# A change to a kernel

A Trainium2 kernel in raw Bass. Each change is traced through the code before it is run; then its result is given, and at the end why.

## The inputs

From the reference program:

~~~python
kernel_name = 'mk_vit_tower_cls_d1_tok_img768_r4_34872f'
~~~

The reference program's inputs, by name, type and shape:

~~~text
x: float32 [32, 3, 84, 84]
cls_tok: float32 [1, 1, 192]
L0_tok_conv_w: float32 [192, 3, 16, 16]
L0_tok_conv_b: float32 [192]
L0_tok_pos_table: float32 [1024, 192]
L0_attn_in_proj_w: float32 [16, 768, 192]
L0_attn_conv_w: float32 [16, 384, 1, 4]
L0_attn_conv_b: float32 [16, 384]
L0_attn_x_proj_w: float32 [16, 80, 384]
L0_attn_dt_proj_w: float32 [16, 384, 48]
L0_attn_dt_proj_b: float32 [16, 384]
L0_attn_A_log: float32 [16, 384, 16]
L0_attn_D: float32 [16, 384]
L0_attn_out_proj_w: float32 [16, 192, 384]
L0_attn_norm_w: float32 [16, 192]
L0_attn_final_norm_w: float32 [192]
L0_ffn_gate_w: float32 [8, 192]
L0_ffn_w13: float32 [8, 1024, 192]
L0_ffn_w2: float32 [8, 192, 512]
L0_ffn_norm_w: float32 [8, 192]
~~~

## The kernel

This version passes the check below. Parts that the changes do not touch are left out, as marked.

~~~python
import concourse.bass as bass
from concourse import mybir
from contextlib import ExitStack
NB, SEQ, D = 32, 26, 192
NTOK = NB * SEQ
TT = 104
NT = NTOK // TT
HB = NB // 2
HT = HB * SEQ
HNT = HT // TT
KP, KC = 128, 6
DC, DP = 2, 96
NL, I, NS, R, K = 16, 384, 16, 48, 4
IC = I // 128
XR = 96
BC0, NBC = 64, 2 * NS
UNITS = NS * IC
TPAD = K - 1 + SEQ
# ... lines 19 to 30 stand in the diff
ACT = mybir.ActivationFunctionType
AX = mybir.AxisListType
def embed_program(nc, a, h0, xres, eps5):
    with ExitStack() as ctx:
        def sb(name, shape, dt=fp32):
            return ctx.enter_context(nc.sbuf_tensor(name, shape, dt))
        def sem(name):
            return ctx.enter_context(nc.semaphore(name))
# ... lines 39 to 46 left out
        patch_in = [sem(f"patch_in{i}") for i in range(KC)]
        w_in, b_in = sem("w_in"), sem("b_in")
        eps_set = sem("eps_set")
        bias_ready, emb_ready, emb_taken = sem("bias_ready"), sem("emb_ready"), sem("emb_taken")
        stat_ready, mv_ready, ln_ready, rstd_ready, x_ready = (
            sem("stat_ready"), sem("mv_ready"), sem("ln_ready"), sem("rstd_ready"), sem("x_ready"))
        with nc.Block() as block:
            @block.sync
            def _(sp):
                sp.dma_start(wconv[:], a["wconv"]).then_inc(w_in, 16)
                for c in range(KC):
                    sp.dma_start(patches[:, c, :], a["patches"][:, c, :]).then_inc(patch_in[c], 16)
                sp.dma_start(posb[:], a["posb"]).then_inc(b_in, 16)
                sp.dma_start(cbias[:], a["cbias"]).then_inc(b_in, 16)
            @block.tensor
            def _(pe):
# ... lines 63 to 65 left out
                for j in range(NT):
                    if j >= 2:
                        pe.wait_ge(emb_taken, j - 1)
                    for c in range(KC):
                        mm = nc.tensor.matmul(ps[j % 2][:TT, :D], patches[:, c, j * TT:(j + 1) * TT],
# ... lines 71 to 73 left out
            def _(dve):
# ... lines 75 to 87 left out
                for j in range(NT):
                    nc.vector.tensor_scalar(xres[:, j, :], h0[:, j, :], mv[:, j, 0:1], rstd[:, j:j + 1],
                                            ALU.subtract, ALU.mult).then_inc(x_ready, 1)
            @block.scalar
            def _(act):
# ... lines 93 to 95 left out
                nc.scalar.activation(rstd[:], mv[:, :, 1], ACT.Ln, bias=eps5[:TT, 0:1]).then_inc(ln_ready, 1)
                act.wait_ge(ln_ready, 1)
                nc.scalar.activation(rstd[:], rstd[:], ACT.Exp, scale=-0.5).then_inc(rstd_ready, 1)
def mamba_program(nc, a, xres, eps5, ident):
    with ExitStack() as ctx:
        def sb(name, shape, dt=fp32):
            return ctx.enter_context(nc.sbuf_tensor(name, shape, dt))
        def sem(name):
            return ctx.enter_context(nc.semaphore(name))
        win = sb("win", [DP, DC, 2 * I])
        nw = sb("nw", [DP, DC])
        chan = sb("chan", [128, IC, K + 2])
        cdiag = sb("cdiag", [128, IC, K, 128])
        wxp = sb("wxp", [128, IC, XR])
        wdt = sb("wdt", [R, I])
        wout = sb("wout", [128, IC, D])
        dskip = sb("dskip", [128, IC])
# ... lines 113 to 119 stand in the diff
        rrms = sb("rrms", [TT, HNT])
        xn = sb("xn", [TT, HNT, D])
        hT = sb("hT", [DP, DC, HT])
        upad = sb("upad", [128, IC, HB, TPAD])
        uc = sb("uc", [128, IC, HT])
        zraw = sb("zraw", [128, IC, HT])
# ... lines 126 to 134 stand in the diff
        dt = [sb(f"dt{h}", [128, IC, HT]) for h in range(2)]
        dtu = [sb(f"dtu{h}", [128, IC, HT]) for h in range(2)]
        parts = [sb(f"parts{h}", [XR, HT], bf16) for h in range(2)]
# ... lines 138 to 156 stand in the diff
        sums_copied, y_ready = sem("sums_copied"), sem("y_ready")
# ... lines 158 to 172 stand in the diff
                def load_pre(l):
                    for dst, src in ((win, "win"), (nw, "nw"), (chan, "chan"), (wxp, "wxp"), (wdt, "wdt")):
                        s = a[src]
                        sp.dma_start(dst[:], s[bass.ds(l, 1)].rearrange(
                            "o p a b -> p (o a) b" if len(s.shape) == 4 else "o p a -> p (o a)")
                        ).then_inc(pre_in, 16)
                def load_post(l):
                    sp.dma_start(wout[:], a["wout"][bass.ds(l, 1)].rearrange("o p a b -> p (o a) b")
                                 ).then_inc(post_in, 16)
                    sp.dma_start(dskip[:], a["dskip"][bass.ds(l, 1)].rearrange("o p a -> p (o a)")
                                 ).then_inc(post_in, 16)
                def load_alog(l):
                    sp.dma_start(alog[:], a["alog"][bass.ds(l, 1)].rearrange("o p a -> p (o a)")
# ... lines 186 to 197 stand in the diff
                load_alog(0)
                load_post(0)
                layer(0, True, False)
                with sp.Fori(1, NL - 1) as l:
                    layer(l, False, False)
                layer(NL - 1, False, True)
# ... lines 204 to 240 stand in the diff
                for slot in range(UNITS):
                    pre(0, slot, 0)
                for h in range(2):
                    step(0, h, h == 0, False)
                with pool.Fori(1, NL - 1) as l:
                    for h in range(2):
                        step(l, h, False, False)
                for h in range(2):
# ... lines 249 to 262 stand in the diff
                            nc.scalar.activation(sq[:], xres[:, o * HNT + j, :], ACT.Square,
                                                 accum_out=ssq[:, j:j + 1]).then_inc(sq_done, 1)
                            act.wait_ge(sq_done, p * HNT + j + 1)
                        nc.scalar.activation(rrms[:], ssq[:], ACT.Ln, bias=eps5[:TT, 0:1], scale=1.0 / D
                                             ).then_inc(rms_ln, 1)
                        act.wait_ge(rms_ln, p + 1)
# ... lines 269 to 339 stand in the diff
                            act.wait_ge(exp_done, k * UNITS)
                        nc.scalar.activation(nega[:], alog[:], ACT.Exp).then_inc(nega_exp, 1)
                        act.wait_ge(nega_exp, l + 1)
                        nc.scalar.mul(nega[:], nega[:], -1.0).then_inc(nega_ready, 1)
# ... lines 344 to 365 stand in the diff
                    for h in range(2):
# ... lines 367 to 373 stand in the diff
                    if slot == 11:
                        dve.wait_ge(rms_ready, p + 1)
# ... lines 376 to 477 stand in the diff
                for h in range(2):
                    step(0, h, h == 0, False)
                with dve.Fori(1, NL - 1) as l:
                    for h in range(2):
                        step(l, h, False, False)
                for h in range(2):
                    step(NL - 1, h, False, h == 1)
                for i in range(IC):
                    finish_y(2 * NL, 1, i, NL * 32)
                for i in range(2):
# ... lines 488 to 593 stand in the diff
                for slot in range(UNITS):
                    pre(0, slot, 0, IC * K)
# ... lines 596 to 606 left out
def gating_program(nc, a, h0, xres, eps5, ident, xl, zT, cw, cws):
    with ExitStack() as ctx:
        def sb(name, shape, dt=fp32):
            return ctx.enter_context(nc.sbuf_tensor(name, shape, dt))
        def sem(name):
            return ctx.enter_context(nc.semaphore(name))
# ... lines 613 to 630 left out
        pb = [ctx.enter_context(nc.psum_tensor(f"pg{i}", [128, 512], fp32)) for i in range(6)]
# ... lines 632 to 642 left out
        with nc.Block() as block:
# ... lines 644 to 682 left out
            def _(pe):
                def transposes(src, ready, full, copied):
                    for b in range(2 * DC):
# ... lines 686 to 689 left out
                        for jj in range(HNT):
                            mm = nc.tensor.transpose(pb[b][:DP, jj * TT:(jj + 1) * TT],
# ... lines 692 to 767 left out
        def sb(name, shape, dt=fp32):
            return ctx.enter_context(nc.sbuf_tensor(name, shape, dt))
        def sem(name):
            return ctx.enter_context(nc.semaphore(name))
# ... lines 772 to 778 left out
        pb = [ctx.enter_context(nc.psum_tensor(f"px{i}", [128, 512], fp32)) for i in range(8)]
# ... lines 780 to 884 left out
def build(nc, a, out):
    with ExitStack() as ctx:
        def sb(name, shape):
            return ctx.enter_context(nc.sbuf_tensor(name, shape, fp32))
# ... lines 889 to 891 left out
        ident = sb("ident", [128, 128])
# ... lines 893 to 904 left out
def kernel(**inputs):
# ... lines 906 to 910 left out
    rows = lambda t, p: t.reshape(t.shape[0], t.shape[1] // p, p, *t.shape[2:]).swapaxes(1, 2)
# ... lines 912 to 924 left out
    wxp = np.zeros((NL, I, XR), np.float32)
    wxp[:, :, :R] = xp[:, :, :R]
    wxp[:, :, BC0:] = xp[:, :, R:]
    chan = np.concatenate([f("L0_attn_conv_w").reshape(NL, I, K), f("L0_attn_conv_b")[:, :, None],
                           f("L0_attn_dt_proj_b")[:, :, None]], 2)
    ident = np.eye(128, dtype=np.float32)
    arrays = {
# ... lines 932 to 934 left out
        "ident": ident, "id3": np.tile(np.eye(NBC, dtype=np.float32), (3, 1)),
# ... lines 936 to 948 left out
    maps, a = {}, {}
# ... lines 950 to 955 stand in the diff
    return r.results[0]["out_0"]
~~~

## The check

Each version is built for the chip and then run in the instruction-level simulator with its race detector on. The run must end, and the outputs must be finite and agree with the reference within bounds. A version can fail by a data race, a semaphore race, a deadlock, NaN or inf, wrong values, a read of memory that it has not written, or a refusal by the build. The simulator fills memory that was never written with NaN and refuses most reads of bytes that still belong to an earlier tile.

## Change 1, to the kernel above

~~~diff
--- before.py
+++ after.py
@@ -19,12 +19,12 @@
 E, FF, CAP = 8, 512, 260
 FC = FF // 128
 LN_SLACK = 1.3e-7
-R_DBU, R_H, R_HC, R_DA = 6, 3, 4, 2
-NPRE = 31
-NPOST = 2 + IC
+R_DBU, R_H, R_HC = 3, 2, 2
+R_DA = 2
+NQ, QS = 4, NS // 4
+J_TR, J_U, J_CONV, J_XP, J_DT, J_Z, NPRE = 0, 2, 5, 8, 9, 12, 15
+O_Y, O_OUT, NPOST = 0, 3, 5
 NSH = NPRE + NPOST
-O_Y, O_OUT = 0, IC
-J_TR, J_U, J_Z0, J_CONV, J_Z1, J_XP, J_DT, J_B = 0, 2, 5, 6, 9, 11, 12, 15
 fp32 = mybir.dt.float32
 bf16 = mybir.dt.bfloat16
 ALU = mybir.AluOpType
@@ -113,7 +113,7 @@
         alog = sb("alog", [128, IC * NS])
         nega = sb("nega", [128, IC * NS])
         id3 = sb("id3", [XR, NBC])
-        sel = sb("sel", [XR, NBC, 128], bf16)
+        sel = sb("sel", [XR, NS, 128], bf16)
         one, third = sb("one", [128, 1]), sb("third", [128, 1])
         sq = sb("sq", [TT, D])
         ssq = sb("ssq", [TT, HNT])
@@ -126,9 +126,9 @@
         gA = sb("gA", [128, IC, HT])
         gB = sb("gB", [128, IC, HT])
         gC = sb("gC", [128, IC, HT])
-        gD = sb("gD", [128, IC, HT])
         gZ = sb("gZ", [128, IC, HT])
         dtr = sb("dtr", [R, HT])
+        brow = sb("brow", [NS, HT])
         resid = sb("resid", [XR, HT])
         u = [sb(f"u{h}", [128, IC, HT]) for h in range(2)]
         zs = [sb(f"zs{h}", [128, IC, HT]) for h in range(2)]
@@ -138,19 +138,19 @@
         sums = sb("sums", [TT, IC, HNT * 128])
         y = sb("y", [128, IC, HT])
         ball = sb("ball", [128, NS, HT])
-        dbu = sb("dbu", [128, R_DBU, HT])
-        hst = sb("hst", [128, R_H, HT])
-        hc = sb("hc", [128, R_HC, HT])
+        dbu = sb("dbu", [128, R_DBU, IC, HT])
+        hst = sb("hst", [128, R_H, IC, HT])
+        hc = sb("hc", [128, R_HC, IC, HT])
         pb = [ctx.enter_context(nc.psum_tensor(f"pm{i}", [128, 512], fp32)) for i in range(8)]
         yacc = pb[0:3]
-        cbank = pb[3:5]
-        dab = pb[5:7]
-        shared = pb[7]
+        cbank = pb[3]
+        dab = pb[4:6]
+        shared = pb[6:8]
         zeroed = sem("zeroed")
         pre_in, post_in, alog_in, id3_in = sem("pre_in"), sem("post_in"), sem("alog_in"), sem("id3_in")
         sel_ready, nega_exp, nega_ready = sem("sel_ready"), sem("nega_exp"), sem("nega_ready")
         diag_ready = sem("diag_ready")
-        sh_full, sh_free = sem("sh_full"), sem("sh_free")
+        sh_full, sh_free = sem("sh_full"), [sem("sh_free0"), sem("sh_free1")]
         exp_done, m1_done, scan_done, c_ready, m2_done, reduce_done = (
             sem("exp_done"), sem("m1_done"), sem("scan_done"), sem("c_ready"), sem("m2_done"),
             sem("reduce_done"))
@@ -158,15 +158,26 @@
         sq_done, rms_ln, rms_ready, xn_ready = sem("sq_done"), sem("rms_ln"), sem("rms_ready"), sem("xn_ready")
         uclamp, uexp, uln, usig, u_ready = sem("uclamp"), sem("uexp"), sem("uln"), sem("usig"), sem("u_ready")
         zclamp, zexp, zln, zsig, z_ready = sem("zclamp"), sem("zexp"), sem("zln"), sem("zsig"), sem("z_ready")
-        bc_hi, bc_r1, bc_mid, parts_ready = sem("bc_hi"), sem("bc_r1"), sem("bc_mid"), sem("parts_ready")
+        bc_hi, bc_mid, parts_ready = sem("bc_hi"), sem("bc_mid"), sem("parts_ready")
+        b_saved = sem("b_saved")
+        b_in = [sem(f"b_in{q}") for q in range(NQ)]
         dclamp, dexp, dln, dpoly = sem("dclamp"), sem("dexp"), sem("dln"), sem("dpoly")
         dpoly4, dpoly3 = sem("dpoly4"), sem("dpoly3")
         dt_ready, dtu_ready = sem("dt_ready"), sem("dtu_ready")
-        CREDIT = 6
+        CREDIT = R_DBU * IC
+        def first_of(x):
+            return isinstance(x, int) and x == 0
         def pre_tile(p, j):
-            return j if isinstance(p, int) and p == 0 else p * NSH - NPOST + j
+            if first_of(p):
+                return j % 2, j // 2, j
+            return (j - NPOST) % 2, p * (NSH // 2) + (j - NPOST) // 2, p * NSH + (j - NPOST)
         def post_tile(k, i):
-            return k * NSH - NPOST + (0 if isinstance(k, int) and k == 2 * NL else NPRE) + i
+            i = i - NPOST + (0 if isinstance(k, int) and k == 2 * NL else NPRE)
+            return i % 2, k * (NSH // 2) + i // 2, k * NSH + i
+        def wait_full(engine, tile):
+            engine.wait_ge(sh_full, tile[2] + 1)
+        def wait_taken(engine, tile):
+            engine.wait_ge(sh_free[tile[0]], tile[1] + 1)
         with nc.Block() as block:
             @block.sync
             def _(sp):
@@ -186,12 +197,13 @@
                                  ).then_inc(alog_in, 16)
                 def layer(l, first, last):
                     if not first:
-                        sp.wait_ge(sh_full, post_tile(2 * l, O_OUT + 1) + 1)
+                        sp.wait_ge(sh_full, post_tile(2 * l, O_OUT + 1)[2] + 1)
                         load_post(l)
                     if not last:
                         sp.wait_ge(nega_ready, l + 1)
                         load_alog(l + 1)
-                        sp.wait_ge(sh_free, pre_tile(2 * l + 1, J_DT + IC - 1) + 1)
+                    if not last:
+                        wait_taken(sp, pre_tile(l * 2 + 1, J_Z + IC - 1))
                         load_pre(l + 1)
                 sp.dma_start(id3[:], a["id3"]).then_inc(id3_in, 16)
                 load_pre(0)
@@ -204,37 +216,42 @@
             @block.gpsimd
             def _(pool):
                 def pre(p, slot, o):
-                    if slot in (22, 23, 24):
-                        i = slot - 22
+                    if slot in (24, 26, 28):
+                        i = (slot - 24) // 2
                         pool.wait_ge(usig, p * IC + i + 1)
                         nc.gpsimd.tensor_tensor(u[o][:, i, :], uc[:, i, :], gA[:, i, :], ALU.mult
                                                 ).then_inc(u_ready, 1)
-                    if slot in (27, 28, 29):
-                        i = slot - 27
+                    if slot in (38, 39, 40):
+                        i = slot - 38
+                        pool.wait_ge(dpoly4, p * IC + i + 1)
+                        nc.gpsimd.tensor_tensor(gC[:, i, :], gC[:, i, :], gA[:, i, :], ALU.mult
+                                                ).then_inc(dpoly3, 1)
+                    if slot in (42, 43, 44):
+                        i = slot - 42
+                        pool.wait_ge(dt_ready, p * IC + i + 1)
+                        nc.gpsimd.tensor_tensor(dtu[o][:, i, :], dt[o][:, i, :], u[o][:, i, :], ALU.mult
+                                                ).then_inc(dtu_ready, 1)
+                    if slot in (45, 46, 47):
+                        i = slot - 45
                         pool.wait_ge(zsig, p * IC + i + 1)
                         nc.gpsimd.tensor_tensor(zs[o][:, i, :], zraw[:, i, :], gZ[:, i, :], ALU.mult
                                                 ).then_inc(z_ready, 1)
-                    if slot in (33, 34, 35):
-                        i = slot - 33
-                        pool.wait_ge(dpoly4, p * IC + i + 1)
-                        nc.gpsimd.tensor_tensor(gC[:, i, :], gC[:, i, :], gA[:, i, :], ALU.mult
-                                                ).then_inc(dpoly3, 1)
-                    if slot in (39, 40, 41):
-                        i = slot - 39
-                        pool.wait_ge(dt_ready, p * IC + i + 1)
-                        nc.gpsimd.tensor_tensor(dtu[o][:, i, :], dt[o][:, i, :], u[o][:, i, :], ALU.mult
-                                                ).then_inc(dtu_ready, 1)
+                def times_b(k, h, n):
+                    if n == 0:
+                        pool.wait_ge(dtu_ready, k * IC + IC)
+                    if n % QS == 0:
+                        pool.wait_ge(b_in[n // QS], k * 16 + 16)
+                    pool.wait_ge(scan_done, k * UNITS + (n + 1) * IC)
+                    nc.gpsimd.tensor_tensor(
+                        dbu[:, n % R_DBU, :, :], dtu[h][:],
+                        ball[:, n, :].rearrange("q (o t) -> q o t", o=1).to_broadcast([128, IC, HT]),
+                        ALU.mult).then_inc(m1_done, 1)
                 def step(l, h, first, last):
                     k = l * 2 + h
                     for v in range(UNITS):
                         n, i = divmod(v, IC)
-                        if v == 0:
-                            pool.wait_ge(dtu_ready, k * IC + IC)
                         if i == 0:
-                            pool.wait_ge(sh_free, pre_tile(k, J_B + n) + 1)
-                        pool.wait_ge(scan_done, k * UNITS + v - R_DBU + 1 + CREDIT)
-                        nc.gpsimd.tensor_tensor(dbu[:, v % R_DBU, :], dtu[h][:, i, :], ball[:, n, :],
-                                                ALU.mult).then_inc(m1_done, 1)
+                            times_b(k, h, n)
                         if not last:
                             pre(k + 1, v, 1 - h)
                 nc.gpsimd.memset(upad[:], 0.0).then_inc(zeroed, 1)
@@ -249,14 +266,35 @@
                     step(NL - 1, h, False, h == 1)
             @block.scalar
             def _(act):
-                def diagonals(l):
-                    for i in range(IC):
-                        for t in range(K):
-                            nc.scalar.activation(cdiag[:, i, t, :], ident[:], ACT.Copy,
-                                                 scale=chan[:, i, t:t + 1]).then_inc(diag_ready, 1)
-                def take(p, j, out, view, func=ACT.Identity, **kw):
-                    act.wait_ge(sh_full, pre_tile(p, j) + 1)
-                    return nc.scalar.activation(out, view, func, **kw)
+                def diagonal(i, t):
+                    nc.scalar.activation(cdiag[:, i, t, :], ident[:], ACT.Copy,
+                                         scale=chan[:, i, t:t + 1]).then_inc(diag_ready, 1)
+                def take(tile, out, rows, func=ACT.Identity, **kw):
+                    wait_full(act, tile)
+                    src = shared[tile[0]][rows, :HT]
+                    if len(out.shape) == 3:
+                        src = src.rearrange("q (b t) -> q b t", t=SEQ)
+                    return nc.scalar.activation(out, src, func, **kw)
+                def sigmoid(x, i, p, clamped, exps, lns, done):
+                    act.wait_ge(clamped, p * IC + i + 1)
+                    nc.scalar.activation(x[:, i, :], x[:, i, :], ACT.Exp, scale=-1.0).then_inc(exps, 1)
+                    act.wait_ge(exps, p * IC + i + 1)
+                    nc.scalar.activation(x[:, i, :], x[:, i, :], ACT.Ln, bias=one[:, 0:1]).then_inc(lns, 1)
+                    act.wait_ge(lns, p * IC + i + 1)
+                    nc.scalar.activation(x[:, i, :], x[:, i, :], ACT.Exp, scale=-1.0).then_inc(done, 1)
+                def save_b(p):
+                    if not first_of(p):
+                        for q in range(NQ):
+                            act.wait_ge(b_in[q], p * 16)
+                    act.wait_ge(bc_hi, p * 3 + 2)
+                    act.dma_start(a["brows"], brow[:]).then_inc(b_saved, 16)
+                def spread_b(p, q):
+                    if not first_of(p):
+                        act.wait_ge(m1_done, p * NS + ((q + 1) * QS - NS))
+                    act.wait_ge(b_saved, p * 16 + 16)
+                    act.dma_start(ball[:, q * QS:(q + 1) * QS, :],
+                                  a["brows"][q * QS:(q + 1) * QS, :].rearrange("(o n) t -> o n t", o=1)
+                                  .to_broadcast([128, QS, HT])).then_inc(b_in[q], 16)
                 def pre(p, slot, o):
                     if slot == 10:
                         for j in range(HNT):
@@ -269,71 +307,52 @@
                         nc.scalar.activation(rrms[:], rrms[:], ACT.Exp, scale=-0.5).then_inc(rms_ready, 1)
                     if slot in (13, 14):
                         c = slot - 13
-                        take(p, J_TR + c, hT[:, c, :], shared[:DP, :HT], scale=nw[:, c:c + 1]
-                             ).then_inc(sh_free, 1)
-                    if slot in (15, 16, 17):
-                        i = slot - 15
-                        take(p, J_U + i, upad[:, i, :, K - 1:],
-                             shared[:, :HT].rearrange("q (b t) -> q b t", t=SEQ)).then_inc(sh_free, 1)
-                    if slot in (18, 22, 23):
-                        i = (18, 22, 23).index(slot)
-                        take(p, J_Z0 if i == 0 else J_Z1 + i - 1, zraw[:, i, :], shared[:, :HT]
-                             ).then_inc(sh_free, 1)
-                    if slot in (19, 20, 21):
-                        i = slot - 19
-                        take(p, J_CONV + i, uc[:, i, :], shared[:, :HT], bias=chan[:, i, K:K + 1]
-                             ).then_inc(sh_free, 1)
-                    if slot in (22, 23, 24):
-                        i = slot - 22
-                        act.wait_ge(uclamp, p * IC + i + 1)
-                        nc.scalar.activation(gA[:, i, :], gA[:, i, :], ACT.Exp, scale=-1.0).then_inc(uexp, 1)
-                        act.wait_ge(uexp, p * IC + i + 1)
-                        nc.scalar.activation(gA[:, i, :], gA[:, i, :], ACT.Ln, bias=one[:, 0:1]).then_inc(uln, 1)
-                        act.wait_ge(uln, p * IC + i + 1)
-                        nc.scalar.activation(gA[:, i, :], gA[:, i, :], ACT.Exp, scale=-1.0).then_inc(usig, 1)
-                    if slot in (24, 25, 26):
-                        i = slot - 24
-                        act.wait_ge(zclamp, p * IC + i + 1)
-                        nc.scalar.activation(gZ[:, i, :], gZ[:, i, :], ACT.Exp, scale=-1.0).then_inc(zexp, 1)
-                        act.wait_ge(zexp, p * IC + i + 1)
-                        nc.scalar.activation(gZ[:, i, :], gZ[:, i, :], ACT.Ln, bias=one[:, 0:1]).then_inc(zln, 1)
-                        act.wait_ge(zln, p * IC + i + 1)
-                        nc.scalar.activation(gZ[:, i, :], gZ[:, i, :], ACT.Exp, scale=-1.0).then_inc(zsig, 1)
-                    if slot == 26:
-                        take(p, J_XP, dtr[:], shared[:R, :HT]).then_inc(bc_hi, 1)
-                        nc.scalar.activation(parts[o][0:NBC, :], shared[BC0:XR, :HT], ACT.Identity
-                                             ).then_inc(bc_hi, 1)
-                    if slot in (28, 29, 30):
-                        i = slot - 28
-                        take(p, J_DT + i, uc[:, i, :], shared[:, :HT], bias=chan[:, i, K + 1:K + 2]
-                             ).then_inc(sh_free, 1)
-                    if slot in (31, 32, 33):
-                        i = slot - 31
+                        t = pre_tile(p, J_TR + c)
+                        take(t, hT[:, c, :], slice(0, DP), scale=nw[:, c:c + 1]).then_inc(sh_free[t[0]], 1)
+                    if slot in (16, 17, 18):
+                        i = slot - 16
+                        t = pre_tile(p, J_U + i)
+                        take(t, upad[:, i, :, K - 1:], slice(0, 128)).then_inc(sh_free[t[0]], 1)
+                    if slot in (20, 22, 24):
+                        i = (slot - 20) // 2
+                        t = pre_tile(p, J_CONV + i)
+                        take(t, uc[:, i, :], slice(0, 128), bias=chan[:, i, K:K + 1]).then_inc(sh_free[t[0]], 1)
+                    if slot in (22, 24, 26):
+                        sigmoid(gA, (slot - 22) // 2, p, uclamp, uexp, uln, usig)
+                    if slot == 30:
+                        t = pre_tile(p, J_XP)
+                        take(t, dtr[:], slice(0, R)).then_inc(bc_hi, 1)
+                        if not first_of(p):
+                            act.wait_ge(b_saved, p * 16)
+                        take(t, brow[:], slice(BC0, BC0 + NS)).then_inc(bc_hi, 1)
+                        take(t, parts[o][0:NBC, :], slice(BC0, XR)).then_inc(bc_hi, 1)
+                        save_b(p)
+                    if slot in (36, 37, 38):
+                        spread_b(p, slot - 36)
+                    if slot in (33, 34, 35):
+                        i = slot - 33
+                        t = pre_tile(p, J_DT + i)
+                        take(t, uc[:, i, :], slice(0, 128), bias=chan[:, i, K + 1:K + 2]
+                             ).then_inc(sh_free[t[0]], 1)
+                    if slot in (36, 37, 38):
+                        i = slot - 36
                         act.wait_ge(dclamp, p * IC + i + 1)
                         nc.scalar.activation(gA[:, i, :], gA[:, i, :], ACT.Exp).then_inc(dexp, 1)
                         act.wait_ge(dexp, p * IC + i + 1)
                         nc.scalar.activation(gC[:, i, :], gA[:, i, :], ACT.Identity, bias=third[:, 0:1],
                                              scale=-0.25).then_inc(dpoly4, 1)
                         nc.scalar.activation(gB[:, i, :], gA[:, i, :], ACT.Ln, bias=one[:, 0:1]).then_inc(dln, 1)
-                    if 31 <= slot < 31 + NS:
-                        n = slot - 31
-                        if prev_units is not None:
-                            act.wait_ge(m1_done, prev_units + n * IC + IC)
-                        take(p, J_B + n, ball[:, n, :], shared[:, :HT]).then_inc(sh_free, 1)
-                prev_units = None
-                act.wait_ge(zeroed, 5)
-                act.wait_ge(pre_in, 80)
-                diagonals(0)
-                for slot in range(UNITS):
-                    pre(0, slot, 0)
-                def copy_sums(k):
-                    for i in range(IC):
-                        act.wait_ge(reduce_done, (k - 1) * UNITS + (UNITS - IC + 1) + i)
-                        nc.scalar.copy(sums[:, i, :], yacc[i][:TT, :]).then_inc(sums_copied, 1)
+                    if slot in (39, 40, 41):
+                        i = slot - 39
+                        t = pre_tile(p, J_Z + i)
+                        take(t, zraw[:, i, :], slice(0, 128)).then_inc(sh_free[t[0]], 1)
+                    if slot in (43, 44, 45):
+                        sigmoid(gZ, slot - 43, p, zclamp, zexp, zln, zsig)
+                def copy_sums(k, i):
+                    act.wait_ge(reduce_done, k * NS)
+                    nc.scalar.copy(sums[:, i, :], yacc[i][:TT, :]).then_inc(sums_copied, 1)
                 def step(l, h, first, last):
-                    nonlocal prev_units
                     k = l * 2 + h
-                    prev_units = k * UNITS
                     if h == 0:
                         act.wait_ge(alog_in, l * 16 + 16)
                         if not first:
@@ -344,22 +363,34 @@
                         act.wait_ge(nega_ready, l + 1)
                     for v in range(UNITS):
                         n, i = divmod(v, IC)
-                        if v == 0:
-                            act.wait_ge(dt_ready, k * IC + IC)
+                        if n == 0:
+                            act.wait_ge(dt_ready, k * IC + i + 1)
                         act.wait_ge(scan_done, k * UNITS + v - R_DA + 1 + CREDIT)
                         nc.scalar.activation(
                             dab[v % R_DA][:, :HT].rearrange("q (b t) -> q b t", t=SEQ)[:, :, 1:],
                             dt[h][:, i, :].rearrange("q (b t) -> q b t", t=SEQ)[:, :, 1:],
                             ACT.Exp, scale=nega[:, i * NS + n:i * NS + n + 1]).then_inc(exp_done, 1)
-                        if v == 1 and not first:
-                            copy_sums(k)
+                        if v in (1, 2, 3) and not first:
+                            copy_sums(k, v - 1)
+                        if v == 5:
+                            spread_b(k, NQ - 1)
                         if not last:
-                            if h == 1 and v == 0:
-                                act.wait_ge(pre_in, l * 80 + 160)
-                                diagonals(l + 1)
+                            if h == 1 and 4 <= v < 10:
+                                if v == 4:
+                                    act.wait_ge(pre_in, l * 80 + 160)
+                                for t in range(2):
+                                    diagonal((v - 4) // 2, (v % 2) * 2 + t)
                             if v == 10 and not first:
-                                act.wait_ge(sh_free, post_tile(k, O_OUT + 1) + 1)
+                                wait_taken(act, post_tile(k, O_OUT))
+                                wait_taken(act, post_tile(k, O_OUT + 1))
                             pre(k + 1, v, 1 - h)
+                act.wait_ge(zeroed, 5)
+                act.wait_ge(pre_in, 80)
+                for i in range(IC):
+                    for t in range(K):
+                        diagonal(i, t)
+                for slot in range(UNITS):
+                    pre(0, slot, 0)
                 for h in range(2):
                     step(0, h, h == 0, False)
                 with act.Fori(1, NL - 1) as l:
@@ -367,7 +398,8 @@
                         step(l, h, False, False)
                 for h in range(2):
                     step(NL - 1, h, False, h == 1)
-                copy_sums(2 * NL)
+                for i in range(IC):
+                    copy_sums(2 * NL, i)
             @block.vector
             def _(dve):
                 def pre(p, slot, o):
@@ -376,102 +408,106 @@
                         for j in range(HNT):
                             nc.vector.tensor_scalar(xn[:, j, :], xres[:, o * HNT + j, :], rrms[:, j:j + 1],
                                                     None, ALU.mult).then_inc(xn_ready, 1)
-                    if slot in (20, 21, 22):
-                        i = slot - 20
-                        dve.wait_ge(sh_free, pre_tile(p, J_CONV + i) + 1)
+                    if slot in (21, 23, 25):
+                        i = (slot - 21) // 2
+                        wait_taken(dve, pre_tile(p, J_CONV + i))
                         nc.vector.tensor_scalar(gA[:, i, :], uc[:, i, :], -40.0, None, ALU.max
                                                 ).then_inc(uclamp, 1)
-                    if slot in (23, 24, 25):
-                        i = slot - 23
-                        dve.wait_ge(sh_free, pre_tile(p, J_Z0 if i == 0 else J_Z1 + i - 1) + 1)
-                        nc.vector.tensor_scalar(gZ[:, i, :], zraw[:, i, :], -40.0, None, ALU.max
-                                                ).then_inc(zclamp, 1)
-                    if slot == 26:
-                        dve.wait_ge(bc_hi, p * 2 + 2)
-                        nc.vector.tensor_tensor(resid[NBC:2 * NBC, :], shared[BC0:XR, :HT], parts[o][0:NBC, :],
-                                                ALU.subtract).then_inc(sh_free, 1)
-                    if slot == 27:
-                        dve.wait_ge(sh_free, pre_tile(p, J_XP) + 1)
+                    if slot == 31:
+                        t = pre_tile(p, J_XP)
+                        dve.wait_ge(bc_hi, p * 3 + 3)
+                        nc.vector.tensor_tensor(resid[NBC:2 * NBC, :], shared[t[0]][BC0:XR, :HT],
+                                                parts[o][0:NBC, :], ALU.subtract).then_inc(sh_free[t[0]], 1)
+                    if slot == 32:
+                        wait_taken(dve, pre_tile(p, J_XP))
                         nc.vector.tensor_copy(parts[o][NBC:2 * NBC, :], resid[NBC:2 * NBC, :]).then_inc(bc_mid, 1)
                         dve.wait_ge(bc_mid, p + 1)
                         nc.vector.tensor_tensor(parts[o][2 * NBC:XR, :], resid[NBC:2 * NBC, :],
                                                 parts[o][NBC:2 * NBC, :], ALU.subtract).then_inc(parts_ready, 1)
-                    if slot in (29, 30, 31):
-                        i = slot - 29
-                        dve.wait_ge(sh_free, pre_tile(p, J_DT + i) + 1)
+                    if slot in (34, 35, 36):
+                        i = slot - 34
+                        wait_taken(dve, pre_tile(p, J_DT + i))
                         nc.vector.tensor_scalar(gA[:, i, :], uc[:, i, :], 17.0, None, ALU.min
                                                 ).then_inc(dclamp, 1)
-                    if slot in (35, 36, 37):
-                        i = slot - 35
+                    if slot in (40, 41, 42):
+                        i = slot - 40
                         dve.wait_ge(dpoly3, p * IC + i + 1)
-                        nc.vector.scalar_tensor_tensor(gD[:, i, :], gC[:, i, :], -0.5, gA[:, i, :],
+                        nc.vector.scalar_tensor_tensor(gC[:, i, :], gC[:, i, :], -0.5, gA[:, i, :],
                                                        ALU.add, ALU.mult).then_inc(dpoly, 1)
                         dve.wait_ge(dpoly, (p * IC + i) * 3 + 1)
-                        nc.vector.scalar_tensor_tensor(gD[:, i, :], gD[:, i, :], 1.0, gA[:, i, :],
+                        nc.vector.scalar_tensor_tensor(gC[:, i, :], gC[:, i, :], 1.0, gA[:, i, :],
                                                        ALU.add, ALU.mult).then_inc(dpoly, 1)
                         dve.wait_ge(dpoly, (p * IC + i) * 3 + 2)
                         dve.wait_ge(dln, p * IC + i + 1)
-                        nc.vector.scalar_tensor_tensor(gD[:, i, :], gB[:, i, :], -LN_SLACK, gD[:, i, :],
+                        nc.vector.scalar_tensor_tensor(gC[:, i, :], gB[:, i, :], -LN_SLACK, gC[:, i, :],
                                                        ALU.add, ALU.max).then_inc(dpoly, 1)
                         dve.wait_ge(dpoly, (p * IC + i) * 3 + 3)
-                        nc.vector.tensor_tensor(dt[o][:, i, :], gD[:, i, :], uc[:, i, :], ALU.max
+                        nc.vector.tensor_tensor(dt[o][:, i, :], gC[:, i, :], uc[:, i, :], ALU.max
                                                 ).then_inc(dt_ready, 1)
+                    if slot in (41, 42, 43):
+                        i = slot - 41
+                        wait_taken(dve, pre_tile(p, J_Z + i))
+                        nc.vector.tensor_scalar(gZ[:, i, :], zraw[:, i, :], -40.0, None, ALU.max
+                                                ).then_inc(zclamp, 1)
                 def finish_y(k, o, i, loads):
+                    t = post_tile(k, O_Y + i)
                     if i == 0:
                         dve.wait_ge(post_in, loads)
-                    dve.wait_ge(sh_full, post_tile(k, O_Y + i) + 1)
+                    wait_full(dve, t)
                     nc.vector.scalar_tensor_tensor(y[:, i, :], u[o][:, i, :], dskip[:, i:i + 1],
-                                                   shared[:, :HT], ALU.mult, ALU.add).then_inc(sh_free, 1)
-                    dve.wait_ge(sh_free, post_tile(k, O_Y + i) + 1)
+                                                   shared[t[0]][:, :HT], ALU.mult, ALU.add
+                                                   ).then_inc(sh_free[t[0]], 1)
+                    wait_taken(dve, t)
                     if i == 0:
                         dve.wait_ge(z_ready, k * IC)
                     nc.vector.tensor_tensor(y[:, i, :], y[:, i, :], zs[o][:, i, :], ALU.mult
                                             ).then_inc(y_ready, 1)
                 def add_residual(k, o, i):
-                    dve.wait_ge(sh_full, post_tile(k, O_OUT + i) + 1)
+                    t = post_tile(k, O_OUT + i)
+                    wait_full(dve, t)
                     j = o * HNT + 2 * i
                     nc.vector.tensor_tensor(xres[:, j:j + 2, :], xres[:, j:j + 2, :],
-                                            shared[:TT, :2 * D].rearrange("q (a d) -> q a d", a=2),
-                                            ALU.add).then_inc(sh_free, 1)
-                def times_c(k, h, v):
-                    n, i = divmod(v, IC)
-                    dve.wait_ge(scan_done, k * UNITS + v + 1 + CREDIT)
+                                            shared[t[0]][:TT, :2 * D].rearrange("q (a d) -> q a d", a=2),
+                                            ALU.add).then_inc(sh_free[t[0]], 1)
+                def times_c(k, n):
+                    dve.wait_ge(scan_done, k * UNITS + (n + 1) * IC + CREDIT)
                     dve.wait_ge(c_ready, k * NS + n + 1)
-                    if v >= R_HC or not (isinstance(k, int) and k == 0):
-                        dve.wait_ge(reduce_done, k * UNITS + v - R_HC + 1)
-                    nc.vector.tensor_tensor(hc[:, v % R_HC, :], hst[:, v % R_H, :], cbank[n % 2][:, :HT],
-                                            ALU.mult).then_inc(m2_done, 1)
+                    if n >= R_HC or not first_of(k):
+                        dve.wait_ge(reduce_done, k * NS + n - R_HC + 1)
+                    nc.vector.tensor_tensor(
+                        hc[:, n % R_HC, :, :], hst[:, n % R_H, :, :],
+                        cbank[:, :HT].rearrange("q (o t) -> q o t", o=1).to_broadcast([128, IC, HT]),
+                        ALU.mult).then_inc(m2_done, 1)
                 def step(l, h, first, last):
                     k = l * 2 + h
                     for v in range(UNITS):
                         n, i = divmod(v, IC)
+                        if i == 0:
+                            dve.wait_ge(m1_done, k * NS + n + 1)
+                            if n >= R_H or not first:
+                                dve.wait_ge(m2_done, k * NS + n - R_H + 1)
                         dve.wait_ge(exp_done, k * UNITS + v + 1)
-                        dve.wait_ge(m1_done, k * UNITS + v + 1)
-                        if v == 0 and not first:
-                            dve.wait_ge(m2_done, k * UNITS)
-                        if v >= R_H:
-                            dve.wait_ge(m2_done, k * UNITS + v - R_H + 1)
-                        nc.vector.tensor_tensor_scan(hst[:, v % R_H, :], dab[v % R_DA][:, :HT],
-                                                     dbu[:, v % R_DBU, :], 0.0, ALU.mult, ALU.add
+                        nc.vector.tensor_tensor_scan(hst[:, n % R_H, i, :], dab[v % R_DA][:, :HT],
+                                                     dbu[:, n % R_DBU, i, :], 0.0, ALU.mult, ALU.add
                                                      ).then_inc(scan_done, 1)
-                        if v >= 1:
-                            times_c(k, h, v - 1)
+                        if i == 1 and n >= 1:
+                            times_c(k, n - 1)
                         if v in (3, 4, 5) and not first:
                             finish_y(k, 1 - h, v - 3, l * 32 + 32 * h)
-                        if v in (7, 9) and not first:
-                            add_residual(k, 1 - h, (v - 7) // 2)
+                        if v in (8, 9) and not first:
+                            add_residual(k, 1 - h, v - 8)
                         if not last:
                             pre(k + 1, v, 1 - h)
-                    times_c(k, h, UNITS - 1)
+                    times_c(k, NS - 1)
                 nc.vector.memset(one[:], 1.0).then_inc(zeroed, 1)
                 nc.vector.memset(third[:], 1.0 / 3.0).then_inc(zeroed, 1)
                 for b in dab:
                     nc.vector.memset(b[:], 0.0).then_inc(zeroed, 1)
-                for r in range(R_DBU):
-                    nc.vector.memset(dbu[:, r, 0:1], 0.0).then_inc(scan_done, 1)
+                for r in range(CREDIT):
+                    nc.vector.memset(dbu[:, r // IC, r % IC, 0:1], 0.0).then_inc(scan_done, 1)
                 dve.wait_ge(id3_in, 16)
-                nc.vector.tensor_copy(sel[:], id3[:].rearrange("q (n o) -> q n o", o=1).to_broadcast([XR, NBC, 128])
-                                      ).then_inc(sel_ready, 1)
+                nc.vector.tensor_copy(sel[:], id3[:, NS:].rearrange("q (n o) -> q n o", o=1)
+                                      .to_broadcast([XR, NS, 128])).then_inc(sel_ready, 1)
                 dve.wait_ge(zeroed, 5)
                 for slot in range(UNITS):
                     pre(0, slot, 0)
@@ -488,106 +524,105 @@
                     add_residual(2 * NL, 1, i)
             @block.tensor
             def _(pe):
-                def open_shared(t):
-                    if not (isinstance(t, int) and t == 0):
-                        pe.wait_ge(sh_free, t)
+                def open_shared(tile):
+                    if not first_of(tile[1]):
+                        pe.wait_ge(sh_free[tile[0]], tile[1])
+                    return shared[tile[0]]
                 def pre(p, slot, o, diagonals):
                     if slot in (12, 13):
                         c = slot - 12
-                        open_shared(pre_tile(p, J_TR + c))
+                        bank = open_shared(pre_tile(p, J_TR + c))
                         pe.wait_ge(xn_ready, p * HNT + HNT)
                         for j in range(HNT):
-                            mm = nc.tensor.transpose(shared[:DP, j * TT:(j + 1) * TT],
+                            mm = nc.tensor.transpose(bank[:DP, j * TT:(j + 1) * TT],
                                                      xn[:, j, c * DP:(c + 1) * DP], ident[:TT, :TT])
                         mm.then_inc(sh_full, 1)
-                    if slot in (14, 15, 16, 17, 21, 22):
-                        q = (14, 15, 16, 17, 21, 22).index(slot)
-                        j = J_U + q if q < 4 else J_Z1 + q - 4
-                        open_shared(pre_tile(p, j))
+                    if slot in (14, 15, 16, 35, 36, 37):
+                        q = (14, 15, 16, 35, 36, 37).index(slot)
+                        bank = open_shared(pre_tile(p, J_U + q if q < IC else J_Z + q - IC))
+                        if q == 0:
+                            wait_taken(pe, pre_tile(p, J_TR))
+                            wait_taken(pe, pre_tile(p, J_TR + 1))
                         for c in range(DC):
-                            mm = nc.tensor.matmul(shared[:, :HT], win[:, c, q * 128:(q + 1) * 128], hT[:, c, :],
+                            mm = nc.tensor.matmul(bank[:, :HT], win[:, c, q * 128:(q + 1) * 128], hT[:, c, :],
                                                   start=(c == 0), stop=(c == DC - 1))
                         mm.then_inc(sh_full, 1)
-                    if slot in (18, 19, 20):
-                        i = slot - 18
-                        open_shared(pre_tile(p, J_CONV + i))
+                    if slot in (17, 19, 21):
+                        i = (slot - 17) // 2
+                        bank = open_shared(pre_tile(p, J_CONV + i))
+                        wait_taken(pe, pre_tile(p, J_U + i))
                         if i == 0:
                             pe.wait_ge(diag_ready, diagonals)
                         for t in range(K):
-                            mm = nc.tensor.matmul(shared[:, :HT], cdiag[:, i, t, :], upad[:, i, :, t:t + SEQ],
+                            mm = nc.tensor.matmul(bank[:, :HT], cdiag[:, i, t, :], upad[:, i, :, t:t + SEQ],
                                                   start=(t == 0), stop=(t == K - 1))
                         mm.then_inc(sh_full, 1)
-                    if slot == 25:
-                        open_shared(pre_tile(p, J_XP))
-                        pe.wait_ge(u_ready, p * IC + IC)
+                    if slot == 28:
+                        bank = open_shared(pre_tile(p, J_XP))
                         for i in range(IC):
-                            mm = nc.tensor.matmul(shared[:XR, :HT], wxp[:, i, :], u[o][:, i, :],
+                            pe.wait_ge(u_ready, p * IC + i + 1)
+                            mm = nc.tensor.matmul(bank[:XR, :HT], wxp[:, i, :], u[o][:, i, :],
                                                   start=(i == 0), stop=(i == IC - 1))
                         mm.then_inc(sh_full, 1)
-                    if slot in (27, 28, 29):
-                        i = slot - 27
-                        open_shared(pre_tile(p, J_DT + i))
-                        nc.tensor.matmul(shared[:, :HT], wdt[:, i * 128:(i + 1) * 128], dtr[:],
+                    if slot in (31, 32, 33):
+                        i = slot - 31
+                        bank = open_shared(pre_tile(p, J_DT + i))
+                        if i == 0:
+                            pe.wait_ge(bc_hi, p * 3 + 1)
+                        nc.tensor.matmul(bank[:, :HT], wdt[:, i * 128:(i + 1) * 128], dtr[:],
                                          start=True, stop=True).then_inc(sh_full, 1)
-                    if 30 <= slot < 30 + NS:
-                        n = slot - 30
-                        open_shared(pre_tile(p, J_B + n))
-                        if n == 0:
-                            pe.wait_ge(parts_ready, p + 1)
-                        nc.tensor.matmul(shared[:, :HT], sel[:, n, :], parts[o][:], start=True, stop=True
-                                         ).then_inc(sh_full, 1)
+                def broadcast_c(k, h, n):
+                    if n == 0:
+                        pe.wait_ge(parts_ready, k + 1)
+                    if n >= 1 or not first_of(k):
+                        pe.wait_ge(m2_done, k * NS + n)
+                    nc.tensor.matmul(cbank[:, :HT], sel[:, n, :], parts[h][:], start=True, stop=True
+                                     ).then_inc(c_ready, 1)
+                def reduce(k, n):
+                    pe.wait_ge(m2_done, k * NS + n + 1)
+                    for i in range(IC):
+                        if n == 0 and not first_of(k):
+                            pe.wait_ge(sums_copied, (k - 1) * IC + i + 1)
+                        for j in range(HNT):
+                            mm = nc.tensor.matmul(yacc[i][:TT, j * 128:(j + 1) * 128],
+                                                  hc[:, n % R_HC, i, j * TT:(j + 1) * TT], ident[:],
+                                                  is_transpose=True, start=(n == 0 and j == 0),
+                                                  stop=(n == NS - 1 and j == HNT - 1), skip_group_check=True)
+                    mm.then_inc(reduce_done, 1)
+                def sums_back(k, i):
+                    bank = open_shared(post_tile(k, O_Y + i))
+                    pe.wait_ge(sums_copied, (k - 1) * IC + i + 1)
+                    for j in range(HNT):
+                        mm = nc.tensor.transpose(bank[:, j * TT:(j + 1) * TT],
+                                                 sums[:, i, j * 128:(j + 1) * 128], ident[:TT, :TT])
+                    mm.then_inc(sh_full, 1)
                 def out_projection(k, i):
-                    open_shared(post_tile(k, O_OUT + i))
+                    bank = open_shared(post_tile(k, O_OUT + i))
                     if i == 0:
                         pe.wait_ge(y_ready, k * IC)
                     for jj in range(2):
                         j = 2 * i + jj
                         for c in range(IC):
-                            mm = nc.tensor.matmul(shared[:TT, jj * D:(jj + 1) * D], y[:, c, j * TT:(j + 1) * TT],
+                            mm = nc.tensor.matmul(bank[:TT, jj * D:(jj + 1) * D], y[:, c, j * TT:(j + 1) * TT],
                                                   wout[:, c, :], start=(c == 0), stop=(c == IC - 1))
-                    mm.then_inc(sh_full, 1)
-                def broadcast_c(k, h, n):
-                    if n >= 2:
-                        pe.wait_ge(m2_done, k * UNITS + (n - 1) * IC)
-                    nc.tensor.matmul(cbank[n % 2][:, :HT], sel[:, NS + n, :], parts[h][:], start=True, stop=True
-                                     ).then_inc(c_ready, 1)
-                def reduce(k, v):
-                    n, i = divmod(v, IC)
-                    pe.wait_ge(m2_done, k * UNITS + v + 1)
-                    if n == 0 and not (isinstance(k, int) and k == 0):
-                        pe.wait_ge(sums_copied, (k - 1) * IC + i + 1)
-                    for j in range(HNT):
-                        mm = nc.tensor.matmul(yacc[i][:TT, j * 128:(j + 1) * 128],
-                                              hc[:, v % R_HC, j * TT:(j + 1) * TT], ident[:],
-                                              is_transpose=True, start=(n == 0 and j == 0),
-                                              stop=(n == NS - 1 and j == HNT - 1), skip_group_check=True)
-                    mm.then_inc(reduce_done, 1)
-                def sums_back(k, i):
-                    open_shared(post_tile(k, O_Y + i))
-                    pe.wait_ge(sums_copied, (k - 1) * IC + i + 1)
-                    for j in range(HNT):
-                        mm = nc.tensor.transpose(shared[:, j * TT:(j + 1) * TT],
-                                                 sums[:, i, j * 128:(j + 1) * 128], ident[:TT, :TT])
                     mm.then_inc(sh_full, 1)
                 def step(l, h, first, last):
                     k = l * 2 + h
                     broadcast_c(k, h, 0)
                     for v in range(UNITS):
                         n, i = divmod(v, IC)
-                        if i == 0 and n + 1 < NS:
-                            broadcast_c(k, h, n + 1)
-                        if v in (1, 2, 3) and not first:
-                            sums_back(k, v - 1)
-                        if v in (5, 7) and not first:
-                            out_projection(k, (v - 5) // 2)
+                        if i == 2 and n >= 1:
+                            broadcast_c(k, h, n)
+                            reduce(k, n - 1)
+                        if v in (2, 3, 4) and not first:
+                            sums_back(k, v - 2)
+                        if v in (6, 7) and not first:
+                            out_projection(k, v - 6)
                         if not last:
                             if h == 1 and v == 14:
                                 pe.wait_ge(pre_in, l * 80 + 160)
                             pre(k + 1, v, 1 - h, (l + 1 + h) * IC * K)
-                        if v >= 2:
-                            reduce(k, v - 2)
-                    reduce(k, UNITS - 2)
-                    reduce(k, UNITS - 1)
+                    reduce(k, NS - 1)
                 pe.wait_ge(zeroed, 5)
                 pe.wait_ge(sel_ready, 1)
                 pe.wait_ge(pre_in, 80)
@@ -950,6 +985,7 @@
     for name, v in arrays.items():
         maps[f"in_{name}"] = np.ascontiguousarray(v)
         a[name] = nc.dram_tensor(f"in_{name}", v.shape, fp32, kind="ExternalInput").ap()
+    a["brows"] = nc.dram_tensor("brows", (NS, HT), fp32, kind="Internal").ap()
     out = nc.dram_tensor("out_0", (NB, SEQ, D), fp32, kind="ExternalOutput").ap()
     build(nc, a, out)
     r = run_bass_kernel_spmd(nc, [maps], core_ids=[0])
~~~

### Trace

1. Hunks in order.
 - Constants: rings R_DBU 3, R_H 2, R_HC 2 now count states n (3 channel blocks each); NPRE 15, NPOST 5, NSH 20; new J_ numbers.
 - `sel` halves; `gD` goes; `brow` comes; `dbu`, `hst`, `hc` gain an IC axis.
 - PSUM: yacc 3, cbank 1, dab 2, shared 2 banks. `sh_free` becomes two semaphores; `b_saved`, `b_in[4]` are new; CREDIT 9; tile helpers return (bank, index, number).
 - SP: load_pre waits on J_Z's last tile. Pool: `times_b` per n, moved slots.
 - ACT: `take`, `sigmoid`, `save_b`/`spread_b` (B through DRAM `brows`), split diagonals, copy_sums per i.
 - DVE: gC in place, times_c per n, new slots. PE: two-bank tiles, single cbank, reduce per n. Host: `brows` Internal.

2. Space. HT = 416, a row is 1664 B. dbu +4992, hst +4992, hc +3328, gD -4992, sel -4096, brow +1664: net +5888 B. Summing the printed mamba tensors gives about 184,000 B, and xres, h0 and ident add about 12,800 B: near 196,800 B against about 212,992 B usable by the Trainium skill's SBUF page. The unseen outer allocations cannot be added, but 16 KB remains. PSUM is 3+1+2+2 = 8 banks exactly.

3. Tile numbering. pre(0): T = 0..14. pre(1): 20-5+j = 15..29. post_tile(1,i): 20+10+i = 30..34. pre(2): 35..49. post_tile(2NL,i): 40NL-5+i, following post_tile(2NL-1) ending at 40NL-6. No gap. Bank is T%2 and index is T//2: pre(1), j=0 gives (-5)%2 = 1 and 10-3 = 7, and 15//2 = 7. PE issues post (v 2,3,4,6,7) before pre (v 12 on), so the order matches.

4. Can two engines' increments of `sh_free` be mixed? `open_shared` waits `sh_free[bank] >= T//2`, so tile T of a bank opens only after T-2 was released. Each tile releases once: J_XP only by DVE's `subtract`, others by their one taker. J_XP is read by three ACT takes, then by DVE after `bc_hi >= 3p+3`, so no bank is read by two engines at once. Closed.

5. PE operands without a shared-bank chain. hT: `wait_taken(pe, J_TR)` and `J_TR + 1` at q == 0. upad: `wait_taken(pe, J_U + i)`. dtr: `bc_hi >= 3p+1`, dtr being the first take. u: `u_ready` per i. The first three replace what the single bank used to imply. Closed.

6. win is now read late, at slots 35..37. Does the reload overtake it? `wait_taken(sp, pre_tile(l * 2 + 1, J_Z + IC - 1))` needs the last Z take, hence its matmul and everything earlier on PE (MATMULs complete in program order) and earlier ACT reads of chan and nw (ScalarE strict FIFO). Diagonals for l+1 wait `pre_in >= 80l+160` at v=4 of h=1; v 4..9 cover (i,t) = (0,0..3), (1,0..3), (2,0..3). PE waits `(l+1+h)*12`. Closed.

7. B path. `take(t, brow[:], slice(BC0, BC0 + NS))` writes brow; `bc_hi >= 3p+2` precedes the DMA to brows. `spread_b` waits `b_saved >= 16p+16`. Overwriting brows for p: `b_in[q] >= 16p` for all q; b_in[3] of p-1 was issued at v=5 of step p-1, before slot 30. Brow rewrite waits `b_saved >= 16p`. Ball quarter q for p waits `m1_done >= 16(p-1)+4(q+1)`: at q=2, 12 products. Quarter 3 at v=5 of step k waits `m1_done >= 16k`. Pool waits `b_in[n//4] >= 16k+16`. Two DMAs on one b_in cannot overlap, since m1_done implies pool passed the earlier count. The last step also reaches v=5, outside `if not last`. The source broadcasts with a step of 0, which the Trainium skill's DMA page allows for a source; the issuing queue is ACT with no cast.

8. dbu ring. `scan_done >= 48k+3(n+1)`; with 9 credits, n=3 needs 3 real scans, those of n=0. At n=0, k=0, 3 credits cover the memsets of slot 0. The scan waits `m1_done >= 16k+n+1`. dab: v waits scan v-2. Closed.

9. hst, hc, cbank. scan n waits `m2_done >= 16k+n-1`, so n-2 was multiplied. times_c(n) waits `reduce_done >= 16k+n-1`, so reduce n-2 is done. broadcast_c(n) waits `m2_done >= 16k+n`. times_c(n-1) sits at DVE v=3n+1 and PE's broadcast_c(n) at v=3n+2, while times_c(n) comes at 3n+4: no cycle. Cross-step: broadcast_c(k,h,0) waits 16k, met by the trailing times_c(15). Its [128,3,416] operand repeats one PSUM view; the other input is SBUF, so only one PSUM tensor input. Closed.

10. yacc. ACT copies at v 1,2,3 after `reduce_done >= 16k`; reduce(k,0) at v=5 waits `sums_copied >= 3(k-1)+i+1`. The old sums readers precede those reduces on PE. sums_back at v 2,3,4; its third opens after DVE's finish_y at v=3. out_projection at 6,7 needs y_ready 3k from DVE v=5; add_residual at 8,9. ACT v=10 waits both O_OUT tiles before reading xres. Closed.

11. Deadlock through pre, middle step. PE 14 waits ACT 14. PE 17 waits U0 and U1 taken (ACT 16, 17). ACT 22 waits DVE 21, which waits ACT 20. Pool 28 waits ACT 26; PE 28 waits pool 28, while DVE 28 needs c_ready from PE 26. PE 32 needs DVE 31, whose times_c(9) needs PE 29. PE 37 (tile 14) waits tile 12, taken at ACT 39; ACT 39's exp needs scan 37, and DVE 37's times_c(11) needs PE 35's broadcast and reduce(9) from PE 32. Nothing returns to PE 37. DVE 40 needs c_ready from PE 38 and dpoly3 from pool 38, which needs ACT 36. Pool 42..44 need DVE 40..42; ACT 43..45 need DVE 41..43; pool 45..47 need those. Acyclic.

12. Scratch reuse. gC in place: ACT writes it after dclamp, pool multiplies (dpoly3), DVE folds it, each step waiting `dpoly`; the next ACT write follows `dt_ready` waited at n==0. gA's second write at DVE 34 follows DT taken, hence XP, hence u_ready. zraw at ACT 39 and gZ at DVE 41 overwrite what pool read at 45..47 a step earlier; both are preceded by scans or m1_done of the new step, later in pool's FIFO per core. zs and u rewrites follow zclamp and uclamp, issued after finish_y. parts rewrite at ACT 30 follows copy_sums' `reduce_done >= 16k`, after the last broadcast on PE. Closed.

13. Values. B now arrives as exact fp32. `sel` from `id3[:, NS:]` selects rows 16..31 of each of three parts, the C rows; B is rows 64..79, matching brow. The polynomial is unchanged with gC for gD. zeroed still counts 1+2+2 = 5.

14. The unseen tail of PE's program is unchanged and fits the new post_tile(2NL) numbering by name. No fault was found. The riskiest new access is the DMA rewriting ball and brows; `act.wait_ge(m1_done, ...)` and the `b_in[q] >= p * 16` waits close it. The forecast is a pass, with residual risk in the long wait chains.

Verdict before the run: it passes the check (chance of passing: 84 in 100).

### Result

The version failed with a data race.

~~~text
RaceCondition: Single-core race (core 0)
WRITE(dbu) without proper synchronization with prior op READ(dbu) which is DVE instruction #164, but this WRITE is only synchronized with DVE instructions through #162.
Prior Instruction I-2836 : DVE TensorScalarPtr wait:S[exp_done]>=46 out=[dt.float32@hst_set+1248:[[2496, 128], [1, 416]]] in=[dt.float32@pm5_set:[[512, 128], [1, 416]], 0, dt.float32@dbu_set:[[3744, 128], [1, 416]]] op0=AluOpType.mult reverse0=False op1=AluOpType.add reverse1=False apply_transpose=False is_tensor_scalar_addr=False is_scalar_tensor_tensor=True is_tensor_tensor_scan=True negate_second_output=False  update:S[scan_done]++1
Current Instruction I-405 :  PL TensorTensor wait:S[scan_done]>=51 out=[dt.float32@dbu_set:[[3744, 128], [1, 1248]]] in=[dt.float32@dtu1_set:[[1248, 128], [1, 1248]], dt.float32@ball_set:[[6656, 128], [0, 3], [1, 416]]] op=AluOpType.mult  update:S[m1_done]++1
~~~

## Trying a fix

The current instruction is Pool's `times_b` product for k=1, n=0: it reads dtu1, writes dbu slot 0 and waits `scan_done` >= 48+3 = 51. The prior one is the DVE scan with `exp_done` >= 46, so k=0, v=45, n=15, i=0, which reads slot 15 % 3 = 0. Less the 9 credits, 51 proves only 42 scans, v=0..41. The wait assumes that a slot returns after three states, but `n % R_DBU` restarts at each step and 16 is not a multiple of 3, so n=15 and the next n=0 share slot 0. The new per-state ring set this off; the old ring of 6 divided 48. A repair can make n=0 wait for all earlier scans, k*48+9. Products n=1 and n=2 reuse slots of n=13 and n=14, and their waits prove 45 and 48 scans, enough. The hst, hc and dab rings, of two, divide their counts.

~~~diff
--- before.py
+++ after.py
@@ -242,5 +242,5 @@
                     if n % QS == 0:
                         pool.wait_ge(b_in[n // QS], k * 16 + 16)
-                    pool.wait_ge(scan_done, k * UNITS + (n + 1) * IC)
+                    pool.wait_ge(scan_done, k * UNITS + (CREDIT if n == 0 else (n + 1) * IC))
                     nc.gpsimd.tensor_tensor(
                         dbu[:, n % R_DBU, :, :], dtu[h][:],
~~~

For n=0 the wait becomes k*48+9, which covers every scan of earlier steps, v=45..47 included; at k=0 the nine memsets meet it. Later products keep waits that match their slots. No space or count changes. The stricter wait needs only scans of the previous step, whose products Pool has already issued, so no cycle appears. The remaining risk is a second fault behind this one, in the DMA path of ball or the two shared banks. Chance of passing: 88 in 100.

The patched version passed the check.

The pass confirms that the threshold at n=0 was the fault: one changed wait cleared it. The patched version was not run on a chip. It cures the fault. From k=1 on the wait asks for what slot 0 needs; at k=0 it asks for nine memsets where slot 0 needs three. The wait by itself let a step's first product overlap the last six scans before it, and slot 0 allows no overlap with the last three. A slot index that runs on across steps, used by both the product and the scan, would also mend it.

## Why change 1 failed

The rule comes from the code's arithmetic: a wait of the form "three states back" protects a ring of three only while the slot index runs on with the count. Here the count in `scan_done` runs on and `n % R_DBU` restarts. Before the change the same form of wait was safe, because 6 slots divide 48 units.

A chip would be harmed too: the Trainium skill's architecture page says that engines synchronize only through semaphores, and none orders Pool behind scans 45 to 47, so state 15's products can be overwritten before they are read.

The trace in hindsight. Step 8 went wrong. It quoted `scan_done >= 48k+3(n+1)`, tested n=3 and the case n=0, k=0, and closed. It never set k=1, n=0 against the slot that `dbu[:, n % R_DBU, :, :]` picks after the reset of `n`, which is the case that fails.

Step 9's rings `hst` and `hc` have 2 slots, which divide 16, so their waits hold across steps too. Step 8's `dab` claim also holds, since 48 is even. Step 14 called the DMA rewriting `brows` and `ball` the riskiest access and overlooked `dbu`, so its "No fault was found" fell with step 8.

To carry over. When a change resizes a ring indexed by a counter that restarts each step while its wait uses a running count, check that the ring size divides the count per step, or that the waits at the start of a step fit the slots after the restart. Trace the first writes of step 1 against the last reads of step 0.
